# Flamingo-style block: two cross-attentions, a routed FFN and a gated FFN

A Trainium2 kernel in raw Bass, and a series of changes to it. Each change is traced through the code, then its result is given.

The kernel processes 2048 tokens as J = 4 blocks of 512 through two cross-attentions, a routed "zone" FFN and a gated FFN. `plan()` builds one list of steps, and every engine walks that list in order, executing the branches that concern it. SP, Pool and ACT issue the DMAs, PE multiplies mostly high and low float32r parts into the PSUM tensors SC, PV and AUX, ACT does exponentials, gelu, silu and copies, and DVE does low parts, transposes and reciprocals. All ordering between engines is by counted semaphores such as `sc_ready`, `exp_done`, `pv_out`, `y_done`, `q_moved` and `m_moved`. Several SBUF buffers share addresses over time, for example PB with HH and HL from `p_at`.

## The inputs

The reference program's inputs, by name, type and shape:

~~~text
x: float32 [2, 1024, 256]
ctx_1024: float32 [2, 77, 256]
g_xattn: float32 [2]
g_ffn: float32 [2]
L0_xattn_Wq: float32 [256, 256]
L0_xattn_Wk: float32 [256, 256]
L0_xattn_Wv: float32 [256, 256]
L0_xattn_lambda_q1: float32 [8]
L0_xattn_lambda_q2: float32 [8]
L0_xattn_lambda_k1: float32 [8]
L0_xattn_lambda_k2: float32 [8]
L0_ffn_W1: float32 [256, 64]
L0_ffn_b1: float32 [64]
L0_ffn_W2: float32 [64, 8]
L0_ffn_b2: float32 [8]
L0_ffn_Wa: float32 [8, 256, 1024]
L0_ffn_Wb: float32 [8, 1024, 256]
L1_xattn_Wq: float32 [256, 256]
L1_xattn_bq: float32 [256]
L1_xattn_Wo: float32 [256, 256]
L1_xattn_bo: float32 [256]
L1_ffn_w_gate: int32 [768, 256]
L1_ffn_w_up: int32 [768, 256]
L1_ffn_w_down: int32 [256, 768]
~~~

## The kernel

This version passes the check below. Parts that the changes do not touch are left out, as marked.

~~~python
from contextlib import ExitStack
import concourse.bass as bass
from concourse import mybir
F32 = mybir.dt.float32
F32R = mybir.dt.float32r
I32 = mybir.dt.int32
U32 = mybir.dt.uint32
ALU = mybir.AluOpType
ACT = mybir.ActivationFunctionType
AX_X = mybir.AxisListType.X
P = 128
B, T, D, S = 2, 1024, 256, 77
NT = 512
J = B * T // NT
TT = NT // P
KC = D // P
G = D // 32
HEADS = (32, 16)
NS = tuple(h // G for h in HEADS)
DV = 16
SCALE = (8 ** -0.5, 16 ** -0.5)
LAMBDA_INIT = 0.8
EPS = 1e-5
NZ, TOPK, RH, FF = 8, 3, 64, 1024
FC = FF // P
Z = B * TOPK
HID = 768
HC = HID // P
DEQ = 1.0 / 127.0
ATT0, FFN0, ATT1, FFN1 = range(4)
SMALL = 13
LAG = 2
ROWS = 96
WIDE = 64
BOTH = (0, 1, 6, 7)
def weave(main, side):
    out = []
    for n, step in enumerate(main):
        out.append(step)
        out += side.get(n, [])
    return out
def spread(side, steps, first, last):
    for i, s in enumerate(steps):
        side.setdefault(first + i * (last - first) // len(steps), []).append(s)
def attention_tile(a, j, side, fillers, left):
    out, gaps = [], {}
    def gap(u):
        gaps.setdefault(u, []).append(len(out))
    for u in range(HEADS[a] // 2):
        out.append(("attend", a, j, u))
        gap(u)
        if u % 2:
            if left:
                done = left.pop(0)
                out.append(("values",) + done)
                gap(u)
                out.append(("outputs",) + done)
                if done[2] % 2:
                    out.append(("mix", a, done[1], done[2] // 2))
                gap(u)
            left.append((a, j, u // 2))
        out += side.get(u, [])
    at = {}
    for filler, first, last in fillers:
        places = [g for u in range(first, last) for g in gaps[u]]
        for i, step in enumerate(filler):
            at.setdefault(places[i * len(places) // len(filler)], []).append(step)
    whole = list(at.get(0, []))
    for i, step in enumerate(out):
        whole.append(step)
        whole += at.get(i + 1, [])
    return whole
def attention_end(left):
    out = []
    while left:
        done = left.pop(0)
        out += [("values",) + done, ("outputs",) + done]
        if done[2] % 2:
            out.append(("mix", done[0], done[1], done[2] // 2))
    return out
def plan():
    def units(a):
        return 8 if a == 0 else 4
    def maxima(a, j, c):
        half = units(a) // 2
        return [("max", a, j, t, c * half + u) for t in range(TT) for u in range(half)]
    def norm(stage, j):
        return [("stats", stage, j, t) for t in range(TT)] + [("norm", stage, j)]
    def norm_in(side, at, stage, j, gap, turn_gap):
        for i, step in enumerate(norm(stage, j)):
            side.setdefault(at + i // 2, []).append(step)
        side.setdefault(at + 2 + gap, []).append(("scale", stage, j))
        side.setdefault(at + 2 + gap + turn_gap, []).append(("turn", stage, j))
    def keys(a, first, last):
        return [("keys", a, i) for i in range(first, last)]
    def moves(a, j):
        return [("q_move", a, j, c) for c in range(KC)]
# ... lines 98 to 103 left out
    for j in range(J):
# ... lines 105 to 117 left out
                side.setdefault(6 + 2 * i, []).append(step)
        if j:
            norm_in(side, 4, FFN0, j - 1, 2, 2)
            side.setdefault(9, []).append(("residual", j - 1))
        if j + 2 < J:
            norm_in(side, 8, ATT0, j + 2, 2, 2)
            side.setdefault(15, []).extend([("query", 0, j + 2), ("q_move", 0, j + 2, 0)])
        if j == 2:
            side.setdefault(12, []).append(("route", 0, 0))
# ... lines 127 to 166 left out
    for j in range(J):
        side, fillers = {}, []
        if j == 0:
            side.setdefault(0, []).extend(norm(ATT1, 3))
            side.setdefault(5, []).extend([("ffn_load", 0), ("ffn_load", 1)])
            side.setdefault(2, []).append(("scale", ATT1, 3))
            side.setdefault(4, []).append(("turn", ATT1, 3))
            side.setdefault(3, []).append(("q_move", 1, 2, 0))
            side.setdefault(7, []).append(("q_move", 1, 2, 1))
        if j == 1:
            side.setdefault(1, []).append(("ffn_split", 0, 0))
            side.setdefault(3, []).append(("ffn_split", 0, 1))
            side.setdefault(4, []).append(("ffn_load", 2))
            side.setdefault(5, []).append(("query", 1, 3))
            side.setdefault(6, []).extend([("q_move", 1, 3, 0), ("ffn_split", 1, 0)])
            side.setdefault(7, []).append(("ffn_split", 1, 1))
            fillers += [(maxima(1, 2, 0), 0, 3), (maxima(1, 2, 1), 4, 7)]
            side.setdefault(4, []).append(("negmax", 1, 2, 0))
            side.setdefault(7, []).append(("negmax", 1, 2, 1))
        if j == 2:
            side.setdefault(0, []).append(("q_move", 1, 3, 1))
            side.setdefault(1, []).append(("ffn_split", 2, 0))
            side.setdefault(3, []).append(("ffn_split", 2, 1))
            fillers += [(maxima(1, 3, 0), 1, 5), (maxima(1, 3, 1), 5, 8)]
            side.setdefault(5, []).append(("negmax", 1, 3, 0))
        if j == 3:
            side.setdefault(0, []).append(("negmax", 1, 3, 1))
        if j:
            side.setdefault(5, []).append(("turn_mix", j - 1))
            side.setdefault(7, []).append(("project", j - 1))
        if j > 1:
            norm_in(side, 0, FFN1, j - 2, 1, 1)
        steps += attention_tile(1, j, side, fillers, left)
    steps += attention_end(left)
    steps += norm(FFN1, 2)
    side = {0: [("scale", FFN1, 2)], 1: [("turn", FFN1, 2)], 3: [("turn_mix", 3)], 5: [("project", 3)],
            6: norm(FFN1, 3), 8: [("scale", FFN1, 3)], 10: [("turn", FFN1, 3)]}
# ... lines 204 to 209 left out
def slots_of(step):
    kind = step[0]
    n = {"turn": KC, "query": KC, "max": 1, "negmax": 1, "route": 1, "out": 2, "turn_mix": KC,
         "project": 2, "keys": 1}.get(kind, 0)
    return [step + (i,) for i in range(n)]
def flamingo(nc, x, ctx_t, g_x, g_f, wq0, wk0, wv0, lq1, lq2, lk1, lk2, w1, b1, w2, b2, wa, wb,
             wq1, bq, bq_c, bq_g, wo, bo, wg, wu, wd, ident_in, pick_in, out):
    PLAN = plan()
# ... lines 218 to 235 left out
    LENT = [[key for key in lent if key in before], [key for key in lent if key not in before]]
    ctx = ExitStack()
    with ctx:
        top = [16512]
        def at(name, shape, dt, offset):
            return nc.alloc_sbuf_tensor_at(name, shape, dt, offset=offset)
        def place(name, shape, dt):
            n = 4
            for s in shape[1:]:
                n *= s
            t = at(name, shape, dt, top[0])
            top[0] += -(-n // 32) * 32
            return t
        X = place("X", [P, J * TT, D], F32)
        XN = place("XN", [P, TT, D], F32)
        XH = place("XH", [P, J, KC, NT], F32R)
        XL = place("XL", [P, J, KC, NT], F32R)
        QH = place("QH", [P, KC, NT], F32R)
        QL = place("QL", [P, KC, NT], F32R)
        QG = [place(f"QG{i}", [P, G, NT], F32R) for i in range(2)]
# ... lines 256 to 259 left out
        KALL = [KA0, KA1]
        KA = [k[:, 0:B * h * S].rearrange("p (b h n) -> p b h n", b=B, h=h) for k, h in zip(KALL, HEADS)]
        KT1 = place("KT1", [P, G, B * S], F32R)
        VALL = [place(f"V{a}", [P, B * D // DV * (DV + 1) + 32 - DV - 1], F32) for a in range(2)]
        V = [v[:, 0:B * D // DV * (DV + 1)].rearrange("p (b h d) -> p b h d", b=B, h=D // DV) for v in VALL]
        p_at = top[0]
        PB = [place(f"PB{i}", [P, 2, NT], F32) for i in range(2)]
        o_at = top[0]
        O = [place(f"O{i}", [P, 8, TT, 32], F32) for i in range(2)]
        MIX = place("MIX", [P, TT, D], F32)
        YS = place("YS", [P, KC, NT], F32)
# ... lines 271 to 275 left out
        NM = place("NM", [P, 2, TT, HEADS[0]], F32)
        NMT = place("NMT", [32 + HEADS[0] // 2, NT], F32R)
        ident = place("ident", [P, P], F32)
        pick = place("pick", [P, sum(NS)], F32)
        BOG = place("BOG", [P, D], F32)
        CF = place("CF", [P, HEADS[0]], F32)
        TG = place("TG", [P, 5], F32)
        GIN = place("GIN", [P, 4], F32)
        LAM2 = place("LAM2", [P, 6], F32)
        BQC = place("BQC", [P, KC], F32)
        BQD = place("BQD", [P, G], F32)
        ST = place("ST", [P, TT, 6], F32)
        MV = place("MV", [P, TT, 2], F32)
        RSTD = place("RSTD", [P, 4, TT], F32)
        AB = place("AB", [P, 2, TT], F32)
        NHALF = place("NHALF", [P, TT], F32)
        RZ = place("RZ", [P, 2, 8, TT], F32)
        POOLED = place("POOLED", [P, KC, J], F32)
        RHID = place("RHID", [RH, 2], F32)
# ... lines 295 to 298 left out
        RT = place("RT", [P, 6, 8], F32)
        RI = place("RI", [P, B, 8], U32)
        WK = place("WK", [P, B, TOPK], F32)
        big = top[0]
        WSA = place("WSA", [P, KC, FF], F32)
        WSB = place("WSB", [P, FC, D], F32)
        split_at = top[0]
        WAH = place("WAH", [P, KC, FF], F32R)
        WAL = place("WAL", [P, KC, FF], F32R)
        WBH = place("WBH", [P, FC, D], F32R)
        WBL = place("WBL", [P, FC, D], F32R)
# ... lines 310 to 313 left out
        WDH = place("WDH", [P, KC, G, 3, 32], F32R)
        WDL = place("WDL", [P, KC, G, 3, 32], F32R)
        WVH = place("WVH", [P, KC, D], F32R)
        WVL = place("WVL", [P, KC, D], F32R)
        CH = place("CH", [P, KC, B * S], F32R)
        CL = place("CL", [P, KC, B * S], F32R)
        CR = place("CR", [P, KC, B * S], F32)
        WOR = place("WOR", [P, KC, D], F32)
        assert top[0] <= pb3_at, top[0]
        top[0] = big
        WKR = place("WKR", [P, KC, D], F32)
        WVR = place("WVR", [P, KC, D], F32)
        WQR = place("WQR", [P, KC, D], F32)
        WQ1R = place("WQ1R", [P, KC, D], F32)
        BQR = place("BQR", [P, D], F32)
        BOR = place("BOR", [P, D], F32)
        LAM = place("LAM", [P, 4, 8], F32)
        pb_at = split_at - 8 * NT
        assert top[0] <= pb_at
        KT = [KT0, KT1]
# ... lines 334 to 336 left out
        WOH = at("WOH", [P, KC, D], F32R, wq_at)
        WOL = at("WOL", [P, KC, D], F32R, wq_at + 2048)
        HH = [at(f"HH{i}", [P, NT], F32R, p_at + 2048 * i) for i in range(2)]
        HL = [at(f"HL{i}", [P, NT], F32R, p_at + 4096 + 2048 * i) for i in range(2)]
        HF = [at(f"HF{i}", [P, NT], F32, ka_at + 4 * (B * HEADS[1] * S + WIDE) + 2048 * i) for i in range(2)]
        SG = [at(f"SG{i}", [P, NT], F32, qg1_at + 2048 * i) for i in range(2)]
        top[0] = big
        WI = [place(f"WI{i}", [P, KC * HID], I32) for i in range(2)]
        WGH = place("WGH", [P, KC, HID], F32R)
        WGL = place("WGL", [P, KC, HID], F32R)
        WUH = place("WUH", [P, KC, HID], F32R)
        WUL = place("WUL", [P, KC, HID], F32R)
        WNH = place("WNH", [P, HC, D], F32R)
        WNL = place("WNL", [P, HC, D], F32R)
        assert top[0] <= 229368, top[0]
        SC = ctx.enter_context(nc.psum_tensor("SC", [P, 2, 2, NT], F32))
        PV = ctx.enter_context(nc.psum_tensor("PV", [P, 2, NT], F32))
        AUX = ctx.enter_context(nc.psum_tensor("AUX", [P, 2, NT], F32))
        def sem(name):
            return ctx.enter_context(nc.semaphore(name))
# ... lines 357 to 373 left out
        hi_ready, qh_ready = sem("hi_ready"), sem("qh_ready")
        gates_done, lam_sum, lam_exp, coef_done = (sem(n) for n in ("gates_done", "lam_sum", "lam_exp", "coef_done"))
        sc_ready, exp_done, pv_done, pv_out = (sem(n) for n in ("sc_ready", "exp_done", "pv_done", "pv_out"))
        pv_set, pb_set = sem("pv_set"), sem("pb_set")
        rz_ready, mixed, mix_hi = sem("rz_ready"), sem("mixed"), sem("mix_hi")
        r_max, r_exp, r_done = sem("r_max"), sem("r_exp"), sem("r_done")
        h_ready, act_done, hl_ready, y_done, ys_ready = (sem(n) for n in ("h_ready", "act_done", "hl_ready", "y_done", "ys_ready"))
        g_ready, silu_done, hf_ready, ghh_ready, ghl_ready, gy_done = (
# ... lines 382 to 386 left out
        def filled(eng, key):
            eng.wait_ge(aux_ready, aux[key] + 1)
        def used(eng, key):
            eng.wait_ge(aux_free[home[key][0]], home[key][1] + 1)
        def query_moved(eng, n, c):
            eng.wait_ge(q_moved[n % 2][c], 16 * sum(6 if m in BOTH else 12 for m in range(n % 2, n + 1, 2)))
            if n in BOTH:
                eng.wait_ge(pool_moved[n][c], 16 * 6)
        def ffn_half(i, h):
            n = KC if i < 2 else HC
            rows = slice(n // 2 * h, n // 2 * (h + 1))
            return (((WGH, WGL), (WUH, WUL), (WNH, WNL))[i],
                    WI[i % 2][:, :].rearrange("p (c n) -> p c n", c=n)[:, rows, :], rows)
        def bank(key):
            n = home[key][0]
            return AUX[:, n, :] if n < 2 else PV[:, 1, :]
        def frees(key):
            return aux_free[home[key][0]]
        units = [HEADS[a] // 2 for a in range(2)]
        def unit(a, j, u):
            return (J * units[0] if a else 0) + units[a] * j + u
        def probs(n):
            return PB[n % 4] if n % 4 < 2 else PB2[0 if n < A0_UNITS else 1][n % 4 - 2]
        def oct_of(a, j, o):
            return unit(a, j, 0) // 4 + o
        A0_UNITS, ALL_UNITS = unit(1, 0, 0), unit(1, J, 0)
        PER = 2 * FC
        ZSTEPS, GSTEPS = PER * Z, HC * J
        NORMS = [s for s in PLAN if s[0] == "norm"]
        OUTS = [s for s in PLAN if s[0] == "out"]
        EVACS = [s for s in PLAN if s[0] == "evac"]
        def zone_end_of(j):
            return PER * (TOPK * (j // 2) + TOPK - 1) + FC * (j % 2 + 1)
        block = ctx.enter_context(nc.Block())
        @block.sync
        def _(sp):
            def chunks(ap):
                return ap.rearrange("(c p) n -> p c n", p=P)
            sp.dma_start(X[:, 0:TT, :], x[0]).then_inc(x_in[0], 16)
            sp.dma_start(WQR[:, :, :], chunks(wq0)).then_inc(wq0_in, 16)
            for dst, src in ((CR, ctx_t), (WKR, wk0), (WVR, wv0)):
                sp.dma_start(dst[:, :, :], chunks(src)).then_inc(kv_in, 16)
            for j in range(1, J):
                sp.dma_start(X[:, TT * j:TT * (j + 1), :], x[j]).then_inc(x_in[j], 16)
            sp.dma_start(WQ1R[:, :, :], chunks(wq1)).then_inc(wq1_in, 16)
            sp.dma_start(WOR[:, :, :], chunks(wo)).then_inc(wo_in, 16)
            sp.dma_start(W1[:, :, :], chunks(w1)).then_inc(wo_in, 16)
            for step in PLAN:
                kind = step[0]
                if kind == "q_move":
                    _, a, j, c = step
                    n = J * a + j
                    if n >= 2:
                        sp.wait_ge(sc_ready, unit((n - 2) // J, (n - 2) % J, 0) + units[(n - 2) // J] * (c + 1) // KC)
                    used(sp, ("query", a, j, c))
                    for r in range(2 if n in BOTH else 4):
                        for q, src in enumerate((QH, QL, QH)):
                            sp.dma_start(QG[n % 2][32 * q:32 * q + 32, 4 * c + r, :].bitcast(F32),
                                         src[32 * r:32 * r + 32, c, :].bitcast(F32)).then_inc(q_moved[n % 2][c], 16)
                elif kind == "negmax":
                    _, a, j, c = step
                    n = J * a + j
                    used(sp, step + (0,))
                    if n < 2:
                        sp.wait_ge(qg_set[n], 1)
                    for g in range(G // KC):
                        at_g = 32 * c + NS[a] * g
                        sp.dma_start(QG[n % 2][ROWS:ROWS + NS[a], G // KC * c + g, :].bitcast(F32),
                                     NMT[at_g:at_g + NS[a], :].bitcast(F32)).then_inc(m_moved[n % 2][G // KC * c + g], 16)
                elif kind == "zone_load":
                    z = step[1]
                    sp.wait_ge(r_done, z // TOPK + 1)
                    if z:
                        sp.wait_ge(zsplit_done, FC * z)
                    else:
                        used(sp, ("keys", 1, 4, 0))
                        sp.wait_ge(coef_done, 1)
                    e = sp.value_load(RI[0:1, z // TOPK, z % TOPK:z % TOPK + 1], min_val=0, max_val=NZ - 1)
                    sp.dma_start(WSA[:, :, :], wa[bass.ds(e, 1)].rearrange("a (c p) n -> p (a c) n", p=P)).then_inc(zone_in, 16)
                    second = wb[bass.ds(e, 1)].rearrange("a (f p) n -> p (a f) n", p=P)
                    sp.dma_start(WSB[:, 0:FC // 2, :], second[:, 0:FC // 2, :]).then_inc(zone_in, 16)
                elif kind == "zone_load2":
                    z = step[1]
                    if z == 0:
                        sp.wait_ge(pv_done, A0_UNITS // 2)
                    second = wb[bass.ds(e, 1)].rearrange("a (f p) n -> p (a f) n", p=P)
                    sp.dma_start(WSB[:, FC // 2:FC, :], second[:, FC // 2:FC, :]).then_inc(late_in, 16)
                elif kind == "ffn_load":
                    i = step[1]
                    sp.wait_ge(y_done, ZSTEPS)
                    sp.wait_ge(zsplit_done, FC * Z)
                    if i == 2:
                        sp.wait_ge(fsplit_done, 2)
                    dst = WI[i % 2][:, :].rearrange("p (c n) -> p c n", c=HC if i == 2 else KC)
                    sp.dma_start(dst, chunks((wg, wu, wd)[i])).then_inc(ffn_in[i], 16)
                elif kind == "out" and step[1] == FFN1:
                    j = step[2]
                    for i in range(2):
                        used(sp, step + (i,))
                    sp.dma_start(out[j], X[:, TT * j:TT * (j + 1), :]).then_inc(stored, 16)
            sp.wait_ge(stored, 16 * J)
        @block.gpsimd
        def _(pool):
            def spread_row(ap):
                return ap.rearrange("(a n) -> a n", a=1).to_broadcast([P, ap.shape[0]])
# ... lines 492 to 500 left out
            def lo_part(dst, raw, hi):
                return pool.tensor_tensor(dst, raw, hi.bitcast(F32), ALU.subtract)
            pool.memset(NHALF[:, :], -0.5).then_inc(pool_set, 1)
            for v in VALL:
                pool.memset(v[:, :], 0.0).then_inc(pool_set, 1)
            pool.wait_ge(pool_set, 3)
            for v in V:
                pool.memset(v[0:S, :, :, DV:DV + 1], 1.0).then_inc(pool_set, 1)
            pool.wait_ge(pool_set, 5)
            for i, kt in enumerate(KT):
                if i:
                    pool.wait_ge(pool_set, 5 + i)
                pool.memset(kt[ROWS:P, :, :].bitcast(F32), 1.0).then_inc(pool_set, 1)
            pool.wait_ge(pool_set, 7)
            pool.memset(QG[1][ROWS:P, :, :].bitcast(F32), 0.0).then_inc(qg_set[1], 1)
            pool.wait_ge(qg_set[1], 1)
            chain = 0
            for step in PLAN:
                kind = step[0]
                if kind == "norm":
# ... lines 521 to 524 left out
                    pool.wait_ge(pool_step, chain)
                    pool.tensor_tensor(RSTD[:, 3, :], RSTD[:, 2, :], RSTD[:, 1, :], ALU.mult).then_inc(rstd_ready, 1)
                elif kind == "residual":
                    j = step[1]
                    pool.wait_ge(gates_done, 1)
                    pool.wait_ge(xn_ready, order["norm", FFN0, j] + 1)
                    pool.tensor_scalar(AB[:, 0, :], RSTD[:, 1, :], TG[:, 2:3], 1.0, ALU.mult, ALU.add).then_inc(pool_step, 1)
                    pool.tensor_scalar(AB[:, 1, :], RSTD[:, 3, :], TG[:, 2:3], 1.0, ALU.mult, ALU.mult).then_inc(pool_step, 1)
# ... lines 533 to 541 left out
                elif kind == "q_move" and J * step[1] + step[2] in BOTH:
                    _, a, j, c = step
                    n = J * a + j
                    if n >= 2:
                        pool.wait_ge(sc_ready, unit((n - 2) // J, (n - 2) % J, 0) + units[(n - 2) // J] * (c + 1) // KC)
                    used(pool, ("query", a, j, c))
                    for r in range(2, 4):
# ... lines 549 to 559 left out
                elif kind == "weights_split" and step[1] == 0:
                    for dst, src in small:
                        pool.dma_start(dst, src).then_inc(small_in, 16)
                    pool.wait_ge(rstd_ready, 1)
                    for buffer in PB + PB2[0]:
                        pool.memset(buffer[64:P, :, :], 0.0).then_inc(pb_set, 1)
                    pool.wait_ge(pb_set, 4)
                elif kind == "mix":
                    _, a, j, o = step
                    n = oct_of(a, j, o)
                    part = O[n % 2]
# ... lines 571 to 588 left out
                    pool.tensor_tensor(part[:, :, :, 0:DV], part[:, :, :, 0:DV],
                                       rz.unsqueeze(3).to_broadcast([P, 8, TT, DV]), ALU.mult).then_inc(pool_step, 1)
                    chain += 1
                    pool.wait_ge(pool_step, chain)
# ... lines 593 to 599 left out
        def _(act):
            copy, ident_f = ACT.Copy, ACT.Identity
            def dup_hi(raw):
                act.activation(WDH[:, :, :, :, :].rearrange("p c g q r -> p (c g) q r"),
                               raw[:, :, :].rearrange("p c (g r) -> p (c g) r", r=32).unsqueeze(2)
                               .to_broadcast([P, KC * G, 3, 32]), copy).then_inc(split_hi, 1)
            for dst, src in ((ident, ident_in), (pick, pick_in)):
                act.dma_start(dst[:, :], src).then_inc(const_in, 16)
            def gated_hi(s):
                act.wait_ge(hf_ready, s + 1)
                if s >= 2:
                    act.wait_ge(gy_done, s - 1)
                act.activation(HH[s % 2][:, :], HF[s % 2][:, :], copy).then_inc(ghh_ready, 1)
            for step in PLAN:
                kind = step[0]
# ... lines 615 to 633 left out
                elif kind == "scale":
                    _, stage, j = step
                    n = order[step]
                    act.wait_ge(rstd_ready, n + 1)
                    if n:
                        filled(act, ("turn",) + NORMS[n - 1][1:] + (KC - 1,))
# ... lines 640 to 673 left out
                elif kind == "negmax":
# ... lines 675 to 677 left out
                    if n:
                        for g in range(G // KC * c, G // KC * (c + 1)):
                            act.wait_ge(m_moved[(n - 1) % 2][g], 16 * ((n - 1) // 2 + 1))
                    n_heads = HEADS[a] // KC
                    act.activation(NMT[32 * c:32 * c + n_heads, :], bank(step + (0,))[0:n_heads, :], copy).then_inc(frees(step + (0,)), 1)
                elif kind == "attend":
                    _, a, j, u = step
                    n = unit(a, j, u)
                    if n == A0_UNITS:
                        filled(act, ("out", FFN0, J - 1, 1))
                    act.wait_ge(sc_ready, n + 1)
                    if n == 0:
                        act.wait_ge(pb_set, 4)
                    if n >= 4:
                        act.wait_ge(pv_done, (n - 4) // 2 + 1)
                    if a == 1 and n < A0_UNITS + 4:
                        act.wait_ge(y_done, ZSTEPS)
                    act.activation(probs(n)[0:S, :, :], SC[0:S, n % 2, :, :], ACT.Exp, scale=SCALE[a]).then_inc(exp_done, 1)
                elif kind == "wo_split":
                    act.wait_ge(wo_in, 32)
                    filled(act, ("query", 0, J - 1, KC - 1))
                    act.activation(WOH[:, :, :], WOR[:, :, :], copy).then_inc(wo_hi, 1)
                elif kind == "route" and step[2] == 0:
# ... lines 701 to 703 left out
                    act.activation(RHID[:, b:b + 1], bank(key)[0:RH, 0:1], ACT.Tanh, bias=B1[:, :],
                                   scale=1.0 / T).then_inc(frees(key), 1)
                elif kind == "route":
                    b = step[1]
# ... lines 708 to 710 left out
                elif kind == "zone_split":
# ... lines 712 to 715 left out
                    if z:
                        act.wait_ge(y_done, PER * (z - 1) + FC + f + 1)
                    else:
                        filled(act, ("keys", 1, 4, 0))
# ... lines 720 to 722 left out
                    act.activation(WBH[:, f, :], WSB[:, f, :], copy,
                                   scale=WK[:, z // TOPK, z % TOPK:z % TOPK + 1]).then_inc(zsplit_hi, 1)
                elif kind == "zone":
                    s = step[1]
                    act.wait_ge(h_ready, s + 1)
                    if s >= 2:
                        act.wait_ge(hl_ready, s - 1)
                    else:
                        act.wait_ge(sc_ready, A0_UNITS)
                    act.activation(HF[s % 2][:, :], PV[:, s % 2, :], ACT.Gelu_apprx_tanh)
                    if s >= 2:
                        act.wait_ge(y_done, s - 1)
                    else:
                        act.wait_ge(pv_done, A0_UNITS // 2)
                    act.activation(HH[s % 2][:, :], PV[:, s % 2, :], ACT.Gelu_apprx_tanh).then_inc(act_done, 1)
                elif kind == "zone_end":
                    act.wait_ge(r_done, B)
                    act.activation(RT[:, 3, 0:1], RT[:, 3, 0:1], ACT.Exp)
                elif kind == "evac":
# ... lines 742 to 745 left out
                    if stage == FFN0:
                        act.wait_ge(y_done, zone_end_of(j))
                    for c in range(KC):
                        if stage == FFN1:
                            act.wait_ge(gy_done if c else gy_half, HC * (j + 1) if c else j + 1)
                        if stage == FFN0:
                            ins = act.activation(YS[:, c, :], SC[:, j % 2, c, :], copy)
# ... lines 753 to 759 left out
                elif kind == "ffn_split":
                    _, i, h = step
                    act.wait_ge(ffn_in[i], 16)
                    dst, src, rows = ffn_half(i, h)
                    act.activation(dst[0][:, rows, :], src, copy).then_inc(fsplit_hi, 1)
                elif kind == "gated":
                    s = step[1]
# ... lines 767 to 769 left out
                    else:
                        act.wait_ge(sc_ready, ALL_UNITS)
                    act.activation(SG[s % 2][:, :], SC[:, s % 2, 0, :], ACT.Silu, scale=DEQ).then_inc(silu_done, 1)
                    if s:
                        gated_hi(s - 1)
# ... lines 775 to 777 left out
        def _(dve):
            chain = [0]
            dve.memset(PV[:, :, :], 0.0).then_inc(pv_set, 1)
            dve.memset(QG[0][ROWS:P, :, :].bitcast(F32), 0.0).then_inc(qg_set[0], 1)
            def link(ins):
                chain[0] += 1
                ins.then_inc(dve_step, 1)
                dve.wait_ge(dve_step, chain[0])
            def lo_part(dst, raw, hi):
                return dve.tensor_tensor(dst, raw, hi.bitcast(F32), ALU.subtract)
            def dup_lo(raw):
                for c in range(KC):
                    ins = lo_part(WDL[:, c, :, :, :],
                                  raw[:, c, :].rearrange("p (g r) -> p g r", r=32).unsqueeze(2).to_broadcast([P, G, 3, 32]),
                                  WDH[:, c, :, :, :])
                return ins
# ... lines 794 to 807 left out
            def keys_by_head(a, b):
                if b == 0:
                    dve.memset(KALL[a][:, B * HEADS[a] * S:B * HEADS[a] * S + WIDE].bitcast(F32), 0.0)
                for s in range(NS[a]):
                    dst = KA[a][:, b, :, :].rearrange("p (g s) n -> p g s n", s=NS[a])[:, :, s, :]
                    col = s + (NS[0] if a else 0)
                    ins = dve.tensor_scalar(dst, KT[a][:, :, b * S:(b + 1) * S].bitcast(F32),
                                            pick[:, col:col + 1], None, ALU.mult)
                ins.then_inc(ka_ready, 1)
            for step in PLAN:
# ... lines 818 to 874 left out
                elif kind == "keys":
                    _, a, i = step
                    key = step + (0,)
                    if i == 3:
                        dve.wait_ge(pool_set, 7)
                        if a == 1:
                            dve.wait_ge(small_in, 16 * SMALL)
                    filled(dve, key)
# ... lines 883 to 891 left out
                elif kind == "heads":
                    _, a, b = step
                    for i in range(3):
                        used(dve, ("keys", a, i, 0))
                    if a == 0:
                        dve.wait_ge(const_in, 32)
                        dve.wait_ge(pool_set, 7)
                    else:
                        dve.wait_ge(sc_ready, A0_UNITS)
                    keys_by_head(a, b)
                elif kind == "query":
# ... lines 903 to 922 left out
                elif kind == "outputs":
# ... lines 924 to 928 left out
                    dve.transpose(O[q // 2 % 2][:, 4 * (q % 2):4 * (q % 2) + 4, :, :].rearrange("p h t d -> p (h t d)"),
                                  PV[:, 0, :]).then_inc(pv_out, 1)
                elif kind == "mix":
                    _, a, j, o = step
                    n = oct_of(a, j, o)
                    dve.wait_ge(pv_out, 2 * n + 2)
                    dve.reciprocal(RZ[:, n % 2, :, :], O[n % 2][:, :, :, DV]).then_inc(rz_ready, 1)
                elif kind == "wo_split":
                    dve.wait_ge(wo_hi, 1)
# ... lines 938 to 956 left out
                elif kind == "zone_split":
# ... lines 958 to 962 left out
                    if z == 0 and f == FC // 2:
                        dve.wait_ge(pv_done, A0_UNITS // 2)
                    dve.scalar_tensor_tensor(WBL[:, f, :], WSB[:, f, :], WK[:, z // TOPK, z % TOPK:z % TOPK + 1],
                                             WBH[:, f, :].bitcast(F32), ALU.mult, ALU.subtract).then_inc(zsplit_done, 1)
                elif kind == "zone":
                    s = step[1]
                    dve.wait_ge(act_done, s + 1)
                    if s >= 2:
                        dve.wait_ge(y_done, s - 1)
                    else:
                        dve.wait_ge(pv_done, A0_UNITS // 2)
                    lo_part(HL[s % 2][:, :], HF[s % 2][:, :], HH[s % 2][:, :]).then_inc(hl_ready, 1)
                elif kind == "out":
                    _, stage, j = step
# ... lines 977 to 997 left out
                elif kind == "ffn_split":
                    _, i, h = step
                    dve.wait_ge(fsplit_hi, 2 * i + h + 1)
                    dst, src, rows = ffn_half(i, h)
                    lo_part(dst[1][:, rows, :], src, dst[0][:, rows, :]).then_inc(fsplit_done, 1)
                elif kind in ("gated", "gated_end"):
                    s = step[1] if kind == "gated" else GSTEPS
# ... lines 1005 to 1012 left out
                    if s:
                        dve.wait_ge(ghh_ready, s)
                        if s >= 3:
                            dve.wait_ge(gy_done, s - 2)
                        lo_part(HL[(s - 1) % 2][:, :], HF[(s - 1) % 2][:, :], HH[(s - 1) % 2][:, :]).then_inc(ghl_ready, 1)
        @block.tensor
        def _(pe):
            def fill(key):
                n, earlier = home[key]
                if earlier:
                    pe.wait_ge(aux_free[n], earlier)
                if key == LENT[0][0]:
                    pe.wait_ge(pv_set, 1)
                if key == LENT[1][0]:
                    pe.wait_ge(act_done, ZSTEPS)
                return bank(key)
            def product(ps, terms, start=True, stop=True):
                passes = [p for lh, ll, rh, rl in terms for p in ((lh, rh), (lh, rl), (ll, rh))]
                for i, (lhs, rhs) in enumerate(passes):
                    ins = pe.matmul(ps, lhs, rhs, start=start and i == 0, stop=stop and i == len(passes) - 1)
                return ins
            def attend_values(a, j, k):
                q = unit(a, j, 0) // 2 + k
                pe.wait_ge(exp_done, 2 * q + 2)
                if q == 0:
                    pe.wait_ge(pv_set, 1)
                if q >= 1:
                    pe.wait_ge(pv_out, q)
                rows = slice(0, P) if a == 0 else slice(0, S)
                for i in range(2):
                    p = probs(2 * q + i)[rows, :, :].rearrange("s i (t q r) -> s i t q r", t=TT, r=32)
                    for n in range(1 if a == 0 else 2):
                        heads = slice(0, 2) if a == 0 else slice(n, n + 1)
                        at_v = (j // 2 * (D // DV) + (2 * k + i if a == 0 else 4 * k + 2 * i + n)) * (DV + 1)
                        v = VALL[a][rows, at_v:at_v + 32]
                        at_h = P * (2 * i + n)
                        for r in range(4):
                            ins = pe.matmul(PV[32 * r:32 * r + 32, 0, at_h:at_h + P * (heads.stop - heads.start)], v,
                                            p[:, heads, :, r, :], start=True, stop=True)
                ins.then_inc(pv_done, 1)
            def zone_out(s):
                z, nt, f = s // PER, s % PER // FC, s % FC
                pe.wait_ge(hl_ready, s + 1)
                first, last = z % TOPK == 0 and f == 0, z % TOPK == TOPK - 1 and f == FC - 1
                if first and z:
                    pe.wait_ge(ys_ready, nt + 1)
                for c in range(KC):
                    cols = slice(P * c, P * (c + 1))
                    ins = product(SC[:, nt, c, :], [(WBH[:, f, cols], WBL[:, f, cols], HH[s % 2][:, :], HL[s % 2][:, :])],
                                  start=first, stop=last)
                ins.then_inc(y_done, 1)
            def gated_out(s):
                j, f = divmod(s, HC)
                pe.wait_ge(ghl_ready, s + 1)
                if f == 0:
                    if j:
                        pe.wait_ge(ys_ready, J + j)
                    else:
                        pe.wait_ge(fsplit_done, 6)
                        pe.wait_ge(pv_out, ALL_UNITS // 2)
                        used(pe, LENT[1][-1])
                for c in range(KC):
                    cols = slice(P * c, P * (c + 1))
                    ins = product(PV[:, c, :], [(WNH[:, f, cols], WNL[:, f, cols], HH[s % 2][:, :], HL[s % 2][:, :])],
                                  start=f == 0, stop=f == HC - 1)
                    if c == 0 and f == HC - 1:
                        ins.then_inc(gy_half, 1)
                ins.then_inc(gy_done, 1)
            pe.wait_ge(const_in, 32)
            for step in PLAN:
# ... lines 1083 to 1120 left out
                elif kind == "max":
                    _, a, j, t, u = step
                    n = J * a + j
                    half = units[a] // 4
                    if t == 0 and u % half == 0:
                        query_moved(pe, n, u // half)
                        pe.wait_ge(ka_ready, B * a + j // 2 + 1)
                    ps = fill(step + (0,))
                    for i in range(4 // NS[a]):
# ... lines 1130 to 1145 left out
                elif kind == "attend":
                    _, a, j, u = step
                    n, m = unit(a, j, u), J * a + j
                    if 2 * u % NS[a] == 0:
                        pe.wait_ge(m_moved[m % 2][2 * u // NS[a]], 16 * (m // 2 + 1))
                    if a == 1 and n < A0_UNITS + 2:
                        pe.wait_ge(ys_ready, 3 + n - A0_UNITS)
                    if n >= 2:
                        pe.wait_ge(exp_done, n - 1)
# ... lines 1155 to 1180 left out
                elif kind == "zone":
# ... lines 1182 to 1191 left out
                    else:
                        pe.wait_ge(pv_out, A0_UNITS // 2)
                        used(pe, LENT[0][-1])
                    cols = slice(P * f, P * (f + 1))
# ... lines 1196 to 1231 left out
                elif kind == "gated":
                    s = step[1]
                    j, f = divmod(s, HC)
                    if f == 0:
                        pe.wait_ge(fsplit_done, 4)
                        for c in range(KC):
                            used(pe, ("turn", FFN1, j, c))
                    if s >= 2:
                        pe.wait_ge(hf_ready, s - 1)
# ... lines 1241 to 1252 left out
def kernel(**inputs):
# ... lines 1254 to 1267 left out
    arrays = {
# ... lines 1269 to 1278 left out
        "bq_c": bq.reshape(KC, P).T, "bq_g": np.tile(bq.reshape(G, 32).T, (3, 1)),
# ... lines 1280 to 1286 left out
    for name, a in arrays.items():
        a = np.ascontiguousarray(a)
        fed[f"in_{name}"] = a
        args.append(nc.dram_tensor(f"in_{name}", a.shape, mybir.dt.from_np(a.dtype), kind="ExternalInput").ap())
    args.append(nc.dram_tensor("out_x", tiles.shape, F32, kind="ExternalOutput").ap())
# ... lines 1292 to 1296 left out
~~~

## The check

Each version is built for the chip and then run in the instruction-level simulator with its race detector on. The run must end, and the outputs must be finite and agree with the reference within bounds. A version can fail by a data race (a PSUM bank conflict among them), a semaphore race, a deadlock, NaN or inf, wrong values, a read of memory that it has not written, or a refusal by the build. The simulator fills memory that was never written with NaN and refuses most reads of bytes that still belong to an earlier tile.

## Change 1, to the kernel above

~~~diff
--- before.py
+++ after.py
@@ -118,7 +118,7 @@
                 side.setdefault(6 + 2 * i, []).append(step)
         if j:
             norm_in(side, 4, FFN0, j - 1, 2, 2)
-            side.setdefault(9, []).append(("residual", j - 1))
+            side.setdefault(11, []).append(("residual", j - 1))
         if j + 2 < J:
             norm_in(side, 8, ATT0, j + 2, 2, 2)
             side.setdefault(15, []).extend([("query", 0, j + 2), ("q_move", 0, j + 2, 0)])
@@ -260,8 +260,7 @@
         KALL = [KA0, KA1]
         KA = [k[:, 0:B * h * S].rearrange("p (b h n) -> p b h n", b=B, h=h) for k, h in zip(KALL, HEADS)]
         KT1 = place("KT1", [P, G, B * S], F32R)
-        VALL = [place(f"V{a}", [P, B * D // DV * (DV + 1) + 32 - DV - 1], F32) for a in range(2)]
-        V = [v[:, 0:B * D // DV * (DV + 1)].rearrange("p (b h d) -> p b h d", b=B, h=D // DV) for v in VALL]
+        V = [place(f"V{a}", [P, B, D // DV, DV + 1], F32) for a in range(2)]
         p_at = top[0]
         PB = [place(f"PB{i}", [P, 2, NT], F32) for i in range(2)]
         o_at = top[0]
@@ -374,7 +373,7 @@
         hi_ready, qh_ready = sem("hi_ready"), sem("qh_ready")
         gates_done, lam_sum, lam_exp, coef_done = (sem(n) for n in ("gates_done", "lam_sum", "lam_exp", "coef_done"))
         sc_ready, exp_done, pv_done, pv_out = (sem(n) for n in ("sc_ready", "exp_done", "pv_done", "pv_out"))
-        pv_set, pb_set = sem("pv_set"), sem("pb_set")
+        pv_set = sem("pv_set")
         rz_ready, mixed, mix_hi = sem("rz_ready"), sem("mixed"), sem("mix_hi")
         r_max, r_exp, r_done = sem("r_max"), sem("r_exp"), sem("r_done")
         h_ready, act_done, hl_ready, y_done, ys_ready = (sem(n) for n in ("h_ready", "act_done", "hl_ready", "y_done", "ys_ready"))
@@ -501,17 +500,14 @@
             def lo_part(dst, raw, hi):
                 return pool.tensor_tensor(dst, raw, hi.bitcast(F32), ALU.subtract)
             pool.memset(NHALF[:, :], -0.5).then_inc(pool_set, 1)
-            for v in VALL:
-                pool.memset(v[:, :], 0.0).then_inc(pool_set, 1)
+            for v in V:
+                pool.memset(v[:, :, :, DV:DV + 1], 1.0).then_inc(pool_set, 1)
             pool.wait_ge(pool_set, 3)
-            for v in V:
-                pool.memset(v[0:S, :, :, DV:DV + 1], 1.0).then_inc(pool_set, 1)
-            pool.wait_ge(pool_set, 5)
             for i, kt in enumerate(KT):
                 if i:
-                    pool.wait_ge(pool_set, 5 + i)
+                    pool.wait_ge(pool_set, 3 + i)
                 pool.memset(kt[ROWS:P, :, :].bitcast(F32), 1.0).then_inc(pool_set, 1)
-            pool.wait_ge(pool_set, 7)
+            pool.wait_ge(pool_set, 5)
             pool.memset(QG[1][ROWS:P, :, :].bitcast(F32), 0.0).then_inc(qg_set[1], 1)
             pool.wait_ge(qg_set[1], 1)
             chain = 0
@@ -560,10 +556,6 @@
                 elif kind == "weights_split" and step[1] == 0:
                     for dst, src in small:
                         pool.dma_start(dst, src).then_inc(small_in, 16)
-                    pool.wait_ge(rstd_ready, 1)
-                    for buffer in PB + PB2[0]:
-                        pool.memset(buffer[64:P, :, :], 0.0).then_inc(pb_set, 1)
-                    pool.wait_ge(pb_set, 4)
                 elif kind == "mix":
                     _, a, j, o = step
                     n = oct_of(a, j, o)
@@ -686,8 +678,6 @@
                     if n == A0_UNITS:
                         filled(act, ("out", FFN0, J - 1, 1))
                     act.wait_ge(sc_ready, n + 1)
-                    if n == 0:
-                        act.wait_ge(pb_set, 4)
                     if n >= 4:
                         act.wait_ge(pv_done, (n - 4) // 2 + 1)
                     if a == 1 and n < A0_UNITS + 4:
@@ -876,7 +866,7 @@
                     _, a, i = step
                     key = step + (0,)
                     if i == 3:
-                        dve.wait_ge(pool_set, 7)
+                        dve.wait_ge(pool_set, 5)
                         if a == 1:
                             dve.wait_ge(small_in, 16 * SMALL)
                     filled(dve, key)
@@ -895,7 +885,7 @@
                         used(dve, ("keys", a, i, 0))
                     if a == 0:
                         dve.wait_ge(const_in, 32)
-                        dve.wait_ge(pool_set, 7)
+                        dve.wait_ge(pool_set, 5)
                     else:
                         dve.wait_ge(sc_ready, A0_UNITS)
                     keys_by_head(a, b)
@@ -1038,16 +1028,14 @@
                     pe.wait_ge(pv_set, 1)
                 if q >= 1:
                     pe.wait_ge(pv_out, q)
-                rows = slice(0, P) if a == 0 else slice(0, S)
                 for i in range(2):
-                    p = probs(2 * q + i)[rows, :, :].rearrange("s i (t q r) -> s i t q r", t=TT, r=32)
+                    p = probs(2 * q + i)[0:S, :, :].rearrange("s i (t q r) -> s i t q r", t=TT, r=32)
                     for n in range(1 if a == 0 else 2):
                         heads = slice(0, 2) if a == 0 else slice(n, n + 1)
-                        at_v = (j // 2 * (D // DV) + (2 * k + i if a == 0 else 4 * k + 2 * i + n)) * (DV + 1)
-                        v = VALL[a][rows, at_v:at_v + 32]
+                        v = V[a][0:S, j // 2, 2 * k + i if a == 0 else 4 * k + 2 * i + n, :]
                         at_h = P * (2 * i + n)
                         for r in range(4):
-                            ins = pe.matmul(PV[32 * r:32 * r + 32, 0, at_h:at_h + P * (heads.stop - heads.start)], v,
+                            ins = pe.matmul(PV[32 * r:32 * r + DV + 1, 0, at_h:at_h + P * (heads.stop - heads.start)], v,
                                             p[:, heads, :, r, :], start=True, stop=True)
                 ins.then_inc(pv_done, 1)
             def zone_out(s):
~~~

The change drops the zero padding of the value and probability buffers, narrows the attention-value matmuls to S rows and DV + 1 output partitions, and schedules the residual steps of blocks 0 to 2 two units later. Two things are to be checked: whether every PV partition that dve.transpose reads has been written, and whether RSTD holds the FFN0 values of block j - 1 when residual reads it.

`dve.memset(PV[:, :, :], 0.0)` writes all 128 partitions, and PE waits for `pv_set` at q == 0. Each value matmul then covers partitions 32r to 32r + 16 for r = 0 to 3, and the other fifteen of each quadrant keep an earlier write. `dve.transpose` reads only written bytes.

The five steps of `norm` go to `at + i // 2`, so `norm_in(side, 4, FFN0, j - 1, 2, 2)` puts its norm at unit 6 and `norm_in(side, 8, ATT0, j + 2, 2, 2)` puts its norm at unit 10. For j = 1 both exist, and the residual of block 0 now stands at 11.

Pool therefore issues the `RSTD[:, 3, :]` product for ATT0 block 3, which posts only `rstd_ready`, and then the residual. The residual waits for `gates_done` and for `xn_ready` at the FFN0 norm's count, and neither covers the newer norm. Its `AB[:, 1, :]` instruction reads `RSTD[:, 3, :]` with no wait on that write; the kernel itself waits on `pool_step` between its dependent Pool instructions. The row is also the wrong one: ATT0 block 3 instead of FFN0 block 0.

Verdict: it fails with a data race.

Result: the version failed with a data race.

~~~text
RaceCondition: Single-core race (core 0)
READ(RSTD_85) without proper synchronization with prior op WRITE(RSTD_85) which is Pool instruction #85, but this READ is only synchronized with Pool instructions through #84.
Prior Instruction I-694 :  PL TensorTensor wait:S[pool_step]>=23 out=[dt.float32@RSTD_85_set+12:[[16, 128], [1, 4]]] in=[dt.float32@RSTD_85_set+8:[[16, 128], [1, 4]], dt.float32@RSTD_85_set+4:[[16, 128], [1, 4]]] op=AluOpType.mult  update:S[rstd_ready]++1
[cut]
~~~

## Change 2, to the kernel above

~~~diff
--- before.py
+++ after.py
@@ -168,34 +168,30 @@
         side, fillers = {}, []
         if j == 0:
             side.setdefault(0, []).extend(norm(ATT1, 3))
-            side.setdefault(5, []).extend([("ffn_load", 0), ("ffn_load", 1)])
-            side.setdefault(2, []).append(("scale", ATT1, 3))
-            side.setdefault(4, []).append(("turn", ATT1, 3))
-            side.setdefault(3, []).append(("q_move", 1, 2, 0))
-            side.setdefault(7, []).append(("q_move", 1, 2, 1))
+            side.setdefault(0, []).extend([("ffn_load", 0), ("ffn_load", 1)])
+            side.setdefault(3, []).extend([("scale", ATT1, 3), ("q_move", 1, 2, 0), ("ffn_split", 0, 0)])
+            side.setdefault(5, []).extend([("turn", ATT1, 3), ("ffn_split", 0, 1), ("ffn_load", 2)])
+            side.setdefault(7, []).extend([("q_move", 1, 2, 1), ("ffn_split", 1, 0)])
         if j == 1:
-            side.setdefault(1, []).append(("ffn_split", 0, 0))
-            side.setdefault(3, []).append(("ffn_split", 0, 1))
-            side.setdefault(4, []).append(("ffn_load", 2))
+            side.setdefault(2, []).append(("ffn_split", 1, 1))
             side.setdefault(5, []).append(("query", 1, 3))
-            side.setdefault(6, []).extend([("q_move", 1, 3, 0), ("ffn_split", 1, 0)])
-            side.setdefault(7, []).append(("ffn_split", 1, 1))
+            side.setdefault(6, []).append(("q_move", 1, 3, 0))
             fillers += [(maxima(1, 2, 0), 0, 3), (maxima(1, 2, 1), 4, 7)]
             side.setdefault(4, []).append(("negmax", 1, 2, 0))
             side.setdefault(7, []).append(("negmax", 1, 2, 1))
         if j == 2:
             side.setdefault(0, []).append(("q_move", 1, 3, 1))
-            side.setdefault(1, []).append(("ffn_split", 2, 0))
-            side.setdefault(3, []).append(("ffn_split", 2, 1))
             fillers += [(maxima(1, 3, 0), 1, 5), (maxima(1, 3, 1), 5, 8)]
             side.setdefault(5, []).append(("negmax", 1, 3, 0))
         if j == 3:
             side.setdefault(0, []).append(("negmax", 1, 3, 1))
+            side.setdefault(2, []).append(("ffn_split", 2, 0))
+            side.setdefault(4, []).append(("ffn_split", 2, 1))
         if j:
             side.setdefault(5, []).append(("turn_mix", j - 1))
             side.setdefault(7, []).append(("project", j - 1))
         if j > 1:
-            norm_in(side, 0, FFN1, j - 2, 1, 1)
+            norm_in(side, 0, FFN1, j - 2, 1, 3)
         steps += attention_tile(1, j, side, fillers, left)
     steps += attention_end(left)
     steps += norm(FFN1, 2)
@@ -564,6 +560,16 @@
                     for buffer in PB + PB2[0]:
                         pool.memset(buffer[64:P, :, :], 0.0).then_inc(pb_set, 1)
                     pool.wait_ge(pb_set, 4)
+                elif kind == "zone_end":
+                    pool.wait_ge(rstd_ready, sum(NORMS.index(s) < NORMS.index(("norm", ATT1, 3)) for s in NORMS))
+                    pool.wait_ge(hl_ready, ZSTEPS)
+                    pool.memset(PB2[1][1][64:P, :, :], 0.0).then_inc(pb_set, 1)
+                    pool.memset(PB2[1][0][64:P, :, :], 0.0).then_inc(pb_set, 1)
+                    for s in range(2):
+                        pool.wait_ge(y_done, ZSTEPS - 1 + s)
+                        pool.memset(HH[s][64:P, :].bitcast(F32), 0.0).then_inc(pb_set, 1)
+                        pool.memset(HL[s][64:P, :].bitcast(F32), 0.0).then_inc(pb_set, 1)
+                    pool.wait_ge(pb_set, 10)
                 elif kind == "mix":
                     _, a, j, o = step
                     n = oct_of(a, j, o)
@@ -691,7 +697,7 @@
                     if n >= 4:
                         act.wait_ge(pv_done, (n - 4) // 2 + 1)
                     if a == 1 and n < A0_UNITS + 4:
-                        act.wait_ge(y_done, ZSTEPS)
+                        act.wait_ge(pb_set, (9, 10, 10, 10)[n - A0_UNITS])
                     act.activation(probs(n)[0:S, :, :], SC[0:S, n % 2, :, :], ACT.Exp, scale=SCALE[a]).then_inc(exp_done, 1)
                 elif kind == "wo_split":
                     act.wait_ge(wo_in, 32)
@@ -1038,13 +1044,12 @@
                     pe.wait_ge(pv_set, 1)
                 if q >= 1:
                     pe.wait_ge(pv_out, q)
-                rows = slice(0, P) if a == 0 else slice(0, S)
                 for i in range(2):
-                    p = probs(2 * q + i)[rows, :, :].rearrange("s i (t q r) -> s i t q r", t=TT, r=32)
+                    p = probs(2 * q + i)[:, :, :].rearrange("s i (t q r) -> s i t q r", t=TT, r=32)
                     for n in range(1 if a == 0 else 2):
                         heads = slice(0, 2) if a == 0 else slice(n, n + 1)
                         at_v = (j // 2 * (D // DV) + (2 * k + i if a == 0 else 4 * k + 2 * i + n)) * (DV + 1)
-                        v = VALL[a][rows, at_v:at_v + 32]
+                        v = VALL[a][:, at_v:at_v + 32]
                         at_h = P * (2 * i + n)
                         for r in range(4):
                             ins = pe.matmul(PV[32 * r:32 * r + 32, 0, at_h:at_h + P * (heads.stop - heads.start)], v,
~~~

The change reschedules the FFN loads, splits and FFN1 turns, and runs the second attention's value matmuls over all 128 rows, with Pool zeroing the padding at zone_end. Two things are to be checked: whether rows 64:P of PB and PB2[1] are zeroed after their last earlier use and before each exp, and whether Pool's rstd_ready, hl_ready and y_done waits can all be met.

Each PB buffer takes 4096 bytes per partition from `p_at`. HH[i] sits at `p_at + 2048 * i` and HL[i] at `p_at + 4096 + 2048 * i`, so the HH pair is PB[0] and the HL pair is PB[1]. Pool clears pair s after `y_done` reaches 95 + s, when `zone_out` has finished with it. `pb_set` goes from 4 to 6 with PB2[1], to 8 with s = 0 and to 10 with s = 1. The exp of unit 64 into PB[0] waits for 9, after both HH memsets, so the zeros are in place in time.

There are ZSTEPS = 96 zone steps, each posting `hl_ready` and `y_done` once, and the waits ask for at most 96. The `rstd_ready` count stops short of `("norm", ATT1, 3)`.

What decides is which tensor last wrote the rows. The exp writes `probs(n)[0:S, :, :]`, rows 0 to 76; rows 77 to 127 were last written through HH. At q = 32 PE reads all 128 rows as PB[0], and the simulator refuses bytes still belonging to HH[0]. That the bytes hold the zeros of the HH memsets does not lift the refusal.

Verdict: it reads memory that it has not written, or goes out of bounds.

Result: the version read memory that it had not written, or went out of bounds.

~~~text
RuntimeError: Attempt to read data for sbuf tensor PB0_62 (id: 19) accessed memory that's potentially conflicting with
  - HH0_126 (line 237, 
~~~

## Change 3, to the kernel above

~~~diff
--- before.py
+++ after.py
@@ -439,7 +439,7 @@
                     if n >= 2:
                         sp.wait_ge(sc_ready, unit((n - 2) // J, (n - 2) % J, 0) + units[(n - 2) // J] * (c + 1) // KC)
                     used(sp, ("query", a, j, c))
-                    for r in range(2 if n in BOTH else 4):
+                    for r in range(2 if n == 0 else 4):
                         for q, src in enumerate((QH, QL, QH)):
                             sp.dma_start(QG[n % 2][32 * q:32 * q + 32, 4 * c + r, :].bitcast(F32),
                                          src[32 * r:32 * r + 32, c, :].bitcast(F32)).then_inc(q_moved[n % 2][c], 16)
@@ -452,7 +452,7 @@
                     for g in range(G // KC):
                         at_g = 32 * c + NS[a] * g
                         sp.dma_start(QG[n % 2][ROWS:ROWS + NS[a], G // KC * c + g, :].bitcast(F32),
-                                     NMT[at_g:at_g + NS[a], :].bitcast(F32)).then_inc(m_moved[n % 2][G // KC * c + g], 16)
+                                     NMT[at_g:at_g + NS[a], :].bitcast(F32)).then_inc(m_moved[n % 2][c], 16)
                 elif kind == "zone_load":
                     z = step[1]
                     sp.wait_ge(r_done, z // TOPK + 1)
@@ -476,7 +476,7 @@
                     sp.wait_ge(y_done, ZSTEPS)
                     sp.wait_ge(zsplit_done, FC * Z)
                     if i == 2:
-                        sp.wait_ge(fsplit_done, 2)
+                        sp.wait_ge(fsplit_done, 1)
                     dst = WI[i % 2][:, :].rearrange("p (c n) -> p c n", c=HC if i == 2 else KC)
                     sp.dma_start(dst, chunks((wg, wu, wd)[i])).then_inc(ffn_in[i], 16)
                 elif kind == "out" and step[1] == FFN1:
~~~

The change has SP move all four query row groups for every block but the first, counts negmax moves on m_moved[n % 2][c], and lowers one ffn_load wait to 1. Two things are to be checked: whether query_moved admits PE only after every QG piece has landed with no competing write, and whether every m_moved entry that PE and ACT wait on reaches its count.

`BOTH` is (0, 1, 6, 7), and for those blocks Pool moves `for r in range(2, 4)`, the six pieces that `query_moved` counts on `pool_moved`. For n = 1 SP's loop now runs r = 0 to 3, so both queues write row groups 2 and 3 of QG[1]. Each waits only for the `("query", a, j, c)` key, and neither waits for the other. The Trainium skill's "DMA: Bandwidth & Descriptors" leaves only a waited completion semaphore to order two DMAs, so the writes to QG[1] race. SP also posts 192 where `query_moved` asks 96, which can admit PE with pieces still in flight.

All four g pieces now post on `m_moved[n % 2][c]`, so entries 2 to 7 receive nothing. PE at u = 4 waits for entry 2, and ACT's `negmax` waits for entries 2 and 3: a second fault, a stall. With n below 2 the racing move's own waits name no `m_moved` entry, and a race is caught when the write is issued, while a stall is reported once nothing can move. The lowered `fsplit_done` wait, which lets WI[0] be overwritten during its second split, lies behind `y_done` at ZSTEPS.

Verdict: it fails with a data race.

Result: the version failed with a data race.

~~~text
RaceCondition: Single-core race (core 0)
WRITE(QG1_56) without proper synchronization with prior op WRITE(QG1_56) that updates pool_moved10 to 16, but this WRITE only waited on pool_moved10 >= 0. Both are SDMA packets (numbered per (queue, engine) ring, over the whole run, in the order their producers registered them): prior is packets on SWDGE queue 0 (qPoolDynamic) engines 0,1,2,3,4,5,6,7,8,9,10,11,12,13,14,15 (#25 on engine 0); current is packets on HWDGE queue of SP (qSPDynamicHW) engines 0,1,2,3,4,5,6,7,8,9,10,11,12,13,14,15 (#33 on engine 0): different DMA queues, and nothing but a waited semaphore orders packets across queues. [cut]
[cut]
~~~

## Change 4, to the kernel above

~~~diff
--- before.py
+++ after.py
@@ -260,8 +260,7 @@
         KALL = [KA0, KA1]
         KA = [k[:, 0:B * h * S].rearrange("p (b h n) -> p b h n", b=B, h=h) for k, h in zip(KALL, HEADS)]
         KT1 = place("KT1", [P, G, B * S], F32R)
-        VALL = [place(f"V{a}", [P, B * D // DV * (DV + 1) + 32 - DV - 1], F32) for a in range(2)]
-        V = [v[:, 0:B * D // DV * (DV + 1)].rearrange("p (b h d) -> p b h d", b=B, h=D // DV) for v in VALL]
+        V = [place(f"V{a}", [P, B, D // DV, DV + 1], F32) for a in range(2)]
         p_at = top[0]
         PB = [place(f"PB{i}", [P, 2, NT], F32) for i in range(2)]
         o_at = top[0]
@@ -374,7 +373,7 @@
         hi_ready, qh_ready = sem("hi_ready"), sem("qh_ready")
         gates_done, lam_sum, lam_exp, coef_done = (sem(n) for n in ("gates_done", "lam_sum", "lam_exp", "coef_done"))
         sc_ready, exp_done, pv_done, pv_out = (sem(n) for n in ("sc_ready", "exp_done", "pv_done", "pv_out"))
-        pv_set, pb_set = sem("pv_set"), sem("pb_set")
+        pv_set = sem("pv_set")
         rz_ready, mixed, mix_hi = sem("rz_ready"), sem("mixed"), sem("mix_hi")
         r_max, r_exp, r_done = sem("r_max"), sem("r_exp"), sem("r_done")
         h_ready, act_done, hl_ready, y_done, ys_ready = (sem(n) for n in ("h_ready", "act_done", "hl_ready", "y_done", "ys_ready"))
@@ -501,17 +500,14 @@
             def lo_part(dst, raw, hi):
                 return pool.tensor_tensor(dst, raw, hi.bitcast(F32), ALU.subtract)
             pool.memset(NHALF[:, :], -0.5).then_inc(pool_set, 1)
-            for v in VALL:
-                pool.memset(v[:, :], 0.0).then_inc(pool_set, 1)
+            for v in V:
+                pool.memset(v[:, :, :, DV:DV + 1], 1.0).then_inc(pool_set, 1)
             pool.wait_ge(pool_set, 3)
-            for v in V:
-                pool.memset(v[0:S, :, :, DV:DV + 1], 1.0).then_inc(pool_set, 1)
-            pool.wait_ge(pool_set, 5)
             for i, kt in enumerate(KT):
                 if i:
-                    pool.wait_ge(pool_set, 5 + i)
+                    pool.wait_ge(pool_set, 3 + i)
                 pool.memset(kt[ROWS:P, :, :].bitcast(F32), 1.0).then_inc(pool_set, 1)
-            pool.wait_ge(pool_set, 7)
+            pool.wait_ge(pool_set, 5)
             pool.memset(QG[1][ROWS:P, :, :].bitcast(F32), 0.0).then_inc(qg_set[1], 1)
             pool.wait_ge(qg_set[1], 1)
             chain = 0
@@ -560,10 +556,6 @@
                 elif kind == "weights_split" and step[1] == 0:
                     for dst, src in small:
                         pool.dma_start(dst, src).then_inc(small_in, 16)
-                    pool.wait_ge(rstd_ready, 1)
-                    for buffer in PB + PB2[0]:
-                        pool.memset(buffer[64:P, :, :], 0.0).then_inc(pb_set, 1)
-                    pool.wait_ge(pb_set, 4)
                 elif kind == "mix":
                     _, a, j, o = step
                     n = oct_of(a, j, o)
@@ -686,8 +678,6 @@
                     if n == A0_UNITS:
                         filled(act, ("out", FFN0, J - 1, 1))
                     act.wait_ge(sc_ready, n + 1)
-                    if n == 0:
-                        act.wait_ge(pb_set, 4)
                     if n >= 4:
                         act.wait_ge(pv_done, (n - 4) // 2 + 1)
                     if a == 1 and n < A0_UNITS + 4:
@@ -876,7 +866,7 @@
                     _, a, i = step
                     key = step + (0,)
                     if i == 3:
-                        dve.wait_ge(pool_set, 7)
+                        dve.wait_ge(pool_set, 5)
                         if a == 1:
                             dve.wait_ge(small_in, 16 * SMALL)
                     filled(dve, key)
@@ -895,7 +885,7 @@
                         used(dve, ("keys", a, i, 0))
                     if a == 0:
                         dve.wait_ge(const_in, 32)
-                        dve.wait_ge(pool_set, 7)
+                        dve.wait_ge(pool_set, 5)
                     else:
                         dve.wait_ge(sc_ready, A0_UNITS)
                     keys_by_head(a, b)
@@ -1038,16 +1028,14 @@
                     pe.wait_ge(pv_set, 1)
                 if q >= 1:
                     pe.wait_ge(pv_out, q)
-                rows = slice(0, P) if a == 0 else slice(0, S)
                 for i in range(2):
-                    p = probs(2 * q + i)[rows, :, :].rearrange("s i (t q r) -> s i t q r", t=TT, r=32)
+                    p = probs(2 * q + i)[0:S, :, :].rearrange("s i (t q r) -> s i t q r", t=TT, r=32)
                     for n in range(1 if a == 0 else 2):
                         heads = slice(0, 2) if a == 0 else slice(n, n + 1)
-                        at_v = (j // 2 * (D // DV) + (2 * k + i if a == 0 else 4 * k + 2 * i + n)) * (DV + 1)
-                        v = VALL[a][rows, at_v:at_v + 32]
+                        v = V[a][0:S, j // 2, 2 * k + i if a == 0 else 4 * k + 2 * i + n, :]
                         at_h = P * (2 * i + n)
                         for r in range(4):
-                            ins = pe.matmul(PV[32 * r:32 * r + 32, 0, at_h:at_h + P * (heads.stop - heads.start)], v,
+                            ins = pe.matmul(PV[32 * r:32 * r + DV + 1, 0, at_h:at_h + P * (heads.stop - heads.start)], v,
                                             p[:, heads, :, r, :], start=True, stop=True)
                 ins.then_inc(pv_done, 1)
             def zone_out(s):
~~~

The change stores V without padding, removes the zero fills of V and PB along with pb_set, and narrows the attention-value matmuls to S rows and DV + 1 output partitions. Two things are to be checked: whether every PV partition that dve.transpose reads has been written, and whether the renumbered pool_set waits still cover the V and KT memsets they guard.

`dve.memset(PV[:, :, :], 0.0)` fills every partition, and PE waits for `pv_set` before its first value matmul. The new outputs are 17 partitions at 32r, with `at_h` stepping through all 512 columns. Partitions 32r + 17 to 32r + 31 keep earlier contents, since a matmul clears bits and not data outside its output (the Trainium skill, "PSUM — Partial Sum Buffer"). The transpose puts them in columns 17 to 31 of O, while `mix` takes `0:DV` and `DV`. The operands are rows 0 to 76 of V and of `probs`, exactly the rows that the exp writes, so the dropped padding is never read; `pb_set` loses its memsets and its one ACT wait together.

`pool_set` now counts 1 for NHALF, 2 for the V ones columns and 2 for KT, five in all. Pool waits for 3 before KT0, for 4 before KT1 and for 5 after it. DVE's `keys` at i == 3 and its `heads` for a == 0 wait for 5, which is every one of these memsets. PE's `max` waits for `ka_ready`, posted after that `heads` wait, so the ones columns precede the attention that reads V.

Verdict: it passes the check.

Result: the version passed the check.
